# Moving the first state group's B/C row splitting from VectorE to GpSimd, with reordered start-up matmuls, copies and scans

A Trainium2 kernel in raw Bass, reviewed for correctness before it was run.

## The reference

~~~python
import numpy as np
import jax
import jax.numpy as jnp
def _softmax(x, axis=-1):
    return jax.nn.softmax(x, axis=axis)
def _gelu(x):
    return jax.nn.gelu(x, approximate=True)
def _silu(x):
    return jax.nn.silu(x)
def _sigmoid(x):
    return jax.nn.sigmoid(x)
def _layernorm(x, axis=-1, eps=1e-05):
    m = jnp.mean(x, axis=axis, keepdims=True)
    v = jnp.var(x, axis=axis, keepdims=True)
    return (x - m) / jnp.sqrt(v + eps)
def _scatter_add(tgt, idx, src, axis=0):
    return tgt.at[idx].add(src)
def _segment_sum(src, seg, n):
    return jax.ops.segment_sum(src, seg, n)
kernel_name = 'mk_conv_attn_hybrid_d2_conv_nhwc256_r4_ff904c'
def setup_inputs(seed: int=0):
    np.random.seed(seed)
    _w = jnp.asarray
    def _rec_inputs():
        import jax
        import jax.numpy as jnp
        _gk = jax.random.key(seed)
        x = -0.0005207 + 1.001 * jax.random.normal(jax.random.fold_in(_gk, 1), (2, 16, 16, 64), jnp.float32)
        return x
    x = _rec_inputs()
    def _L0_conv_setup():
        import jax, jax.numpy as jnp
        import numpy as np
        B, H, W = (2, 16, 16)
        D_MODEL, D_STATE, DT_RANK = (64, 16, 16)
        D_INNER = 2 * D_MODEL
        def _selective_scan(u, delta, A, Bm, Cm, Dv):
            def step(h, inp):
                dt, bt, ct, ut = inp
                h = jnp.exp(dt[..., None] * A) * h + (dt * ut)[..., None] * bt[:, None, :]
                return (h, jnp.einsum('bdn,bn->bd', h, ct))
            h0 = jnp.zeros(u.shape[:2] + (A.shape[1],), u.dtype)
            xs = (jnp.moveaxis(delta, 2, 0), jnp.moveaxis(Bm, 2, 0), jnp.moveaxis(Cm, 2, 0), jnp.moveaxis(u, 2, 0))
            _, ys = jax.lax.scan(step, h0, xs)
            return jnp.moveaxis(ys, 0, 2) + Dv[None, :, None] * u
        def _forward(x, in_proj_w, conv_w, conv_b, xproj_w, dt_w, dt_b, A_logs, Ds, out_proj_w):
            b, h, w, _ = x.shape
            n, r = (D_STATE, DT_RANK)
            l = h * w
            xz = x @ in_proj_w
            xi, z = jnp.split(xz, 2, axis=-1)
            xc = jnp.transpose(xi, (0, 3, 1, 2))
            xc = jax.lax.conv_general_dilated(xc, conv_w, (1, 1), ((1, 1), (1, 1)), dimension_numbers=('NCHW', 'OIHW', 'NCHW'))
            xc = jax.nn.silu(xc + conv_b[None, :, None, None])
            x_dbl = jnp.einsum('bchw,oc->bohw', xc, xproj_w)
            half = x_dbl.shape[1] // 2
            hw_flat = x_dbl[:, :half].reshape(b, half, l)
            wh_flat = jnp.transpose(x_dbl[:, half:], (0, 1, 3, 2)).reshape(b, half, l)
            def split_params(flat):
                dts, bc = (flat[:, :2 * r], flat[:, 2 * r:])
                return ((dts[:, :r], dts[:, r:]), (bc[:, :n], bc[:, n:2 * n]), (bc[:, 2 * n:3 * n], bc[:, 3 * n:]))
            (hd1, hd2), (hb1, hb2), (hc1, hc2) = split_params(hw_flat)
            (wd1, wd2), (wb1, wb2), (wc1, wc2) = split_params(wh_flat)
            hw_x = xc.reshape(b, -1, l)
            wh_x = jnp.transpose(xc, (0, 1, 3, 2)).reshape(b, -1, l)
            xs = jnp.stack([hw_x, hw_x[:, ::-1], wh_x, wh_x[:, ::-1]])
            dt_stack = jnp.stack([hd1, hd2, wd1, wd2])
            Bst = jnp.stack([hb1, hb2, wb1, wb2])
            Cst = jnp.stack([hc1, hc2, wc1, wc2])
            dts = jnp.einsum('kbrl,kdr->kbdl', dt_stack, dt_w)
            delta = jax.nn.softplus(dts + dt_b[:, None, :, None])
            A = -jnp.exp(A_logs)
            ys = jax.vmap(_selective_scan)(xs, delta, A, Bst, Cst, Ds)
            y = ys.sum(0)
            y = jnp.transpose(y, (0, 2, 1)).reshape(b, h, w, -1)
            y = y * jax.nn.silu(z)
            return y @ out_proj_w
        key = jax.random.key(seed)
        ks = jax.random.split(key, 8)
        f = lambda k, shape, s=0.02: jax.random.normal(k, shape, dtype=jnp.float32) * s
        x = jax.random.normal(ks[0], (B, H, W, D_MODEL), dtype=jnp.float32)
        in_proj_w = f(ks[1], (D_MODEL, 2 * D_INNER))
        conv_w = f(ks[2], (D_INNER, D_INNER, 3, 3))
        conv_b = jnp.zeros((D_INNER,), jnp.float32)
        xproj_w = f(ks[3], (4 * (DT_RANK + 2 * D_STATE), D_INNER))
        std = DT_RANK ** (-0.5)
        dt_w = jax.random.uniform(ks[4], (4, D_INNER, DT_RANK), jnp.float32, -std, std)
        dt = jnp.exp(jax.random.uniform(ks[5], (4, D_INNER), jnp.float32) * (np.log(0.1) - np.log(0.001)) + np.log(0.001)).clip(0.0001)
        dt_b = dt + jnp.log(-jnp.expm1(-dt))
        A_logs = jnp.log(jnp.tile(jnp.arange(1, D_STATE + 1, dtype=jnp.float32)[None, None, :], (4, D_INNER, 1)))
        Ds = jnp.ones((4, D_INNER), jnp.float32)
        out_proj_w = f(ks[6], (D_INNER, D_MODEL))
        return dict(x=x, in_proj_w=in_proj_w, conv_w=conv_w, conv_b=conv_b, xproj_w=xproj_w, dt_w=dt_w, dt_b=dt_b, A_logs=A_logs, Ds=Ds, out_proj_w=out_proj_w)
    _L0_conv_all = _L0_conv_setup()
    _L0_conv_in = {k: v for k, v in _L0_conv_all.items() if k in ('in_proj_w', 'conv_w', 'conv_b', 'xproj_w', 'dt_w', 'dt_b', 'A_logs', 'Ds', 'out_proj_w')}
    del _L0_conv_all
    def _L1_attn_setup():
        import jax, jax.numpy as jnp
        import numpy as np
        W = 3
        key = jax.random.key(seed)
        ks = jax.random.split(key, 7)
        B, N, D = (8, 1024, 64)
        s = 1.0 / np.sqrt(D)
        return {'x': jax.random.normal(ks[0], (B, N, D), jnp.float32), 'Wq': jax.random.normal(ks[1], (D, D), jnp.float32) * s, 'bq': jax.random.normal(ks[2], (D,), jnp.float32) * 0.01, 'Wk': jax.random.normal(ks[3], (D, D), jnp.float32) * s, 'bk': jax.random.normal(ks[4], (D,), jnp.float32) * 0.01, 'Wv': jax.random.normal(ks[5], (D, D), jnp.float32) * s, 'bv': jax.random.normal(ks[6], (D,), jnp.float32) * 0.01}
    _L1_attn_all = _L1_attn_setup()
    _L1_attn_in = {k: v for k, v in _L1_attn_all.items() if k in ('Wq', 'bq', 'Wk', 'bk', 'Wv', 'bv')}
    del _L1_attn_all
    def _L1_ffn_setup():
        import jax, jax.numpy as jnp
        import numpy as np
        N_EXPERTS = 8
        TOP_K = 2
        key = jax.random.key(seed)
        ks = jax.random.split(key, 5)
        B, T, C, E, H = (8, 512, 64, 8, 682)
        scale = 1.0 / np.sqrt(C)
        return {'x': jax.random.normal(ks[0], (B, T, C), dtype=jnp.float32), 'router_w': jax.random.normal(ks[1], (E, C), dtype=jnp.float32) * scale, 'w1': jax.random.normal(ks[2], (E, H, C), dtype=jnp.float32) * scale, 'w2': jax.random.normal(ks[3], (E, C, H), dtype=jnp.float32) * (1.0 / np.sqrt(H)), 'w3': jax.random.normal(ks[4], (E, H, C), dtype=jnp.float32) * scale}
    _L1_ffn_all = _L1_ffn_setup()
    _L1_ffn_in = {k: v for k, v in _L1_ffn_all.items() if k in ('router_w', 'w1', 'w2', 'w3')}
    del _L1_ffn_all
    return {'x': x, 'L0_conv_in_proj_w': _L0_conv_in['in_proj_w'], 'L0_conv_conv_w': _L0_conv_in['conv_w'], 'L0_conv_conv_b': _L0_conv_in['conv_b'], 'L0_conv_xproj_w': _L0_conv_in['xproj_w'], 'L0_conv_dt_w': _L0_conv_in['dt_w'], 'L0_conv_dt_b': _L0_conv_in['dt_b'], 'L0_conv_A_logs': _L0_conv_in['A_logs'], 'L0_conv_Ds': _L0_conv_in['Ds'], 'L0_conv_out_proj_w': _L0_conv_in['out_proj_w'], 'L1_attn_Wq': _L1_attn_in['Wq'], 'L1_attn_bq': _L1_attn_in['bq'], 'L1_attn_Wk': _L1_attn_in['Wk'], 'L1_attn_bk': _L1_attn_in['bk'], 'L1_attn_Wv': _L1_attn_in['Wv'], 'L1_attn_bv': _L1_attn_in['bv'], 'L1_ffn_router_w': _L1_ffn_in['router_w'], 'L1_ffn_w1': _L1_ffn_in['w1'], 'L1_ffn_w2': _L1_ffn_in['w2'], 'L1_ffn_w3': _L1_ffn_in['w3']}
def reference(x, L0_conv_in_proj_w, L0_conv_conv_w, L0_conv_conv_b, L0_conv_xproj_w, L0_conv_dt_w, L0_conv_dt_b, L0_conv_A_logs, L0_conv_Ds, L0_conv_out_proj_w, L1_attn_Wq, L1_attn_bq, L1_attn_Wk, L1_attn_bk, L1_attn_Wv, L1_attn_bv, L1_ffn_router_w, L1_ffn_w1, L1_ffn_w2, L1_ffn_w3):
    import jax
    import jax.numpy as jnp
    def _L0_conv_ref(x, in_proj_w, conv_w, conv_b, xproj_w, dt_w, dt_b, A_logs, Ds, out_proj_w):
        import jax, jax.numpy as jnp
        import numpy as np
        B, H, W = (2, 16, 16)
        D_MODEL, D_STATE, DT_RANK = (64, 16, 16)
        D_INNER = 2 * D_MODEL
        def _selective_scan(u, delta, A, Bm, Cm, Dv):
            def step(h, inp):
                dt, bt, ct, ut = inp
                h = jnp.exp(dt[..., None] * A) * h + (dt * ut)[..., None] * bt[:, None, :]
                return (h, jnp.einsum('bdn,bn->bd', h, ct))
            h0 = jnp.zeros(u.shape[:2] + (A.shape[1],), u.dtype)
            xs = (jnp.moveaxis(delta, 2, 0), jnp.moveaxis(Bm, 2, 0), jnp.moveaxis(Cm, 2, 0), jnp.moveaxis(u, 2, 0))
            _, ys = jax.lax.scan(step, h0, xs)
            return jnp.moveaxis(ys, 0, 2) + Dv[None, :, None] * u
        def _forward(x, in_proj_w, conv_w, conv_b, xproj_w, dt_w, dt_b, A_logs, Ds, out_proj_w):
            b, h, w, _ = x.shape
            n, r = (D_STATE, DT_RANK)
            l = h * w
            xz = x @ in_proj_w
            xi, z = jnp.split(xz, 2, axis=-1)
            xc = jnp.transpose(xi, (0, 3, 1, 2))
            xc = jax.lax.conv_general_dilated(xc, conv_w, (1, 1), ((1, 1), (1, 1)), dimension_numbers=('NCHW', 'OIHW', 'NCHW'))
            xc = jax.nn.silu(xc + conv_b[None, :, None, None])
            x_dbl = jnp.einsum('bchw,oc->bohw', xc, xproj_w)
            half = x_dbl.shape[1] // 2
            hw_flat = x_dbl[:, :half].reshape(b, half, l)
            wh_flat = jnp.transpose(x_dbl[:, half:], (0, 1, 3, 2)).reshape(b, half, l)
            def split_params(flat):
                dts, bc = (flat[:, :2 * r], flat[:, 2 * r:])
                return ((dts[:, :r], dts[:, r:]), (bc[:, :n], bc[:, n:2 * n]), (bc[:, 2 * n:3 * n], bc[:, 3 * n:]))
            (hd1, hd2), (hb1, hb2), (hc1, hc2) = split_params(hw_flat)
            (wd1, wd2), (wb1, wb2), (wc1, wc2) = split_params(wh_flat)
            hw_x = xc.reshape(b, -1, l)
            wh_x = jnp.transpose(xc, (0, 1, 3, 2)).reshape(b, -1, l)
            xs = jnp.stack([hw_x, hw_x[:, ::-1], wh_x, wh_x[:, ::-1]])
            dt_stack = jnp.stack([hd1, hd2, wd1, wd2])
            Bst = jnp.stack([hb1, hb2, wb1, wb2])
            Cst = jnp.stack([hc1, hc2, wc1, wc2])
            dts = jnp.einsum('kbrl,kdr->kbdl', dt_stack, dt_w)
            delta = jax.nn.softplus(dts + dt_b[:, None, :, None])
            A = -jnp.exp(A_logs)
            ys = jax.vmap(_selective_scan)(xs, delta, A, Bst, Cst, Ds)
            y = ys.sum(0)
            y = jnp.transpose(y, (0, 2, 1)).reshape(b, h, w, -1)
            y = y * jax.nn.silu(z)
            return y @ out_proj_w
        return _forward(x, in_proj_w, conv_w, conv_b, xproj_w, dt_w, dt_b, A_logs, Ds, out_proj_w)
    def _L1_attn_ref(x, Wq, bq, Wk, bk, Wv, bv):
        import jax, jax.numpy as jnp
        import numpy as np
        W = 3
        B, N, D = x.shape
        scale = jnp.asarray(np.sqrt(D), x.dtype)
        Q = x @ Wq.T + bq
        K = x @ Wk.T + bk
        V = x @ Wv.T + bv
        offsets = jnp.arange(-W, W + 1)
        pos = jnp.arange(N)[:, None] + offsets[None, :]
        valid = (pos >= 0) & (pos < N)
        idx = jnp.clip(pos, 0, N - 1)
        Kw = K[:, idx]
        Vw = V[:, idx]
        scores = jnp.einsum('bnd,bnwd->bnw', Q, Kw) / scale
        scores = jnp.where(valid[None], scores, jnp.asarray(-jnp.inf, scores.dtype))
        probs = jax.nn.softmax(scores, axis=-1)
        return jnp.einsum('bnw,bnwd->bnd', probs, Vw)
    def _L1_ffn_ref(x, router_w, w1, w2, w3):
        import jax, jax.numpy as jnp
        import numpy as np
        N_EXPERTS = 8
        TOP_K = 2
        B, T, C = x.shape
        flat = x.reshape(-1, C)
        logits = flat @ router_w.T
        probs = jax.nn.softmax(logits, axis=-1)
        topk_probs, topk_idx = jax.lax.top_k(probs, TOP_K)
        topk_probs = topk_probs / (jnp.sum(topk_probs, axis=-1, keepdims=True) + 1e-09)
        onehot = jax.nn.one_hot(topk_idx, N_EXPERTS, dtype=flat.dtype)
        gates = jnp.einsum('nk,nke->ne', topk_probs, onehot)
        h1 = jnp.einsum('nc,ehc->neh', flat, w1)
        h3 = jnp.einsum('nc,ehc->neh', flat, w3)
        h = jax.nn.silu(h1) * h3
        y = jnp.einsum('neh,ech->nec', h, w2)
        out = jnp.einsum('ne,nec->nc', gates, y)
        return out.reshape(B, T, C)
    def _gn(v, G=32, eps=1e-05):
        B_, H_, W_, C_ = v.shape
        g = v.reshape(B_, H_, W_, G, C_ // G)
        m = jnp.mean(g, axis=(1, 2, 4), keepdims=True)
        s = jnp.var(g, axis=(1, 2, 4), keepdims=True)
        return ((g - m) / jnp.sqrt(s + eps)).reshape(v.shape)
    def _ln_c(v, eps=1e-06):
        m = jnp.mean(v, axis=-1, keepdims=True)
        s = jnp.var(v, axis=-1, keepdims=True)
        return (v - m) / jnp.sqrt(s + eps)
    def _ln_t(v, eps=1e-05):
        m = jnp.mean(v, axis=-1, keepdims=True)
        s = jnp.var(v, axis=-1, keepdims=True)
        return (v - m) / jnp.sqrt(s + eps)
    def _to_tokens(v):
        B_, H_, W_, C_ = v.shape
        return v.reshape(B_, H_ * W_, C_)
    def _from_tokens(t, like):
        return t.reshape(like.shape)
    x = x + _L0_conv_ref(_gn(x), L0_conv_in_proj_w, L0_conv_conv_w, L0_conv_conv_b, L0_conv_xproj_w, L0_conv_dt_w, L0_conv_dt_b, L0_conv_A_logs, L0_conv_Ds, L0_conv_out_proj_w)
    t = _to_tokens(x)
    t = t + _L1_attn_ref(_ln_t(t), L1_attn_Wq, L1_attn_bq, L1_attn_Wk, L1_attn_bk, L1_attn_Wv, L1_attn_bv)
    t = t + _L1_ffn_ref(_ln_t(t), L1_ffn_router_w, L1_ffn_w1, L1_ffn_w2, L1_ffn_w3)
    x = _from_tokens(t, x)
    return x
_drawn_inputs = setup_inputs
def setup_inputs(seed=0):
    import zlib
    import numpy as np
    out = dict(_drawn_inputs(seed))
    spreads = {'L0_conv_conv_b': (0.0, 0.527), 'L0_conv_Ds': (1.0, 0.6)}
    factors = {'L0_conv_in_proj_w': 3.381,
     'L0_conv_conv_w': 3.506,
     'L0_conv_xproj_w': 8.0,
     'L0_conv_dt_w': 8.0,
     'L0_conv_dt_b': 8.0,
     'L0_conv_A_logs': 8.0,
     'L0_conv_out_proj_w': 3.843,
     'L1_attn_bq': 8.114,
     'L1_attn_bk': 64.0,
     'L1_attn_bv': 3.203}
    for name, (base, spread) in spreads.items():
        noise = np.random.default_rng([zlib.crc32(name.encode()), seed]).standard_normal(out[name].shape)
        drawn = base * np.exp(spread * noise) if base else spread * noise
        out[name] = jnp.asarray(drawn.astype(out[name].dtype))
    for name, factor in factors.items():
        out[name] = (out[name] * factor).astype(out[name].dtype)
    return out
~~~

## The kernel before

This version passed the check below.

Parts that the change does not touch are left out, as marked.

~~~python
import concourse.bass as bass
from concourse import mybir
from contextlib import ExitStack
FP32 = mybir.dt.float32
BF16 = mybir.dt.bfloat16
ALU = mybir.AluOpType
ACT = mybir.ActivationFunctionType
AX = mybir.AxisListType
B, H, W, C = 2, 16, 16, 64
L = H * W
T = B * L
P = 128
NT = T // P
D = 2 * C
N = 16
R = 16
K = 4
G = 32
E = 8
HID = 682
BODY = 4
LAG = 5
PAIRS = E // 2
STEPS = -(-2 * HID // P)
SHARED = HID // P
CUT = HID - SHARED * P
GROUPS = SHARED + 1
ORDER = [t for j in range(SHARED) for t in (j, SHARED + 1 + j)] + [SHARED]
TAPS = 9
WARM_UP = 6
FOLDS = 5
FOLD_PAIRS = 3
Z_AT = 3 * N + 6
GATED = 4 * BODY
QK_AT = 3 * N
DELTA_AT = 7
TIMES_AT = [9, N + 2, 2 * N + 2]
PROJECT_AT = [7, N + 2, 2 * N + 2]
TURN_AT = [1, N - 1, N + 12, 2 * N + 12]
SCALED = [11, 13, 15,
# ... lines 41 to 43 left out
SCALE_LEAD = 2
ROWS_FROM = 4
EARLY_PAIRS = 2
DIRECT = 3
ROWS = 6
REACH = 3
WIN = P + 4
NEG = -1.0e30
def hybrid_kernel(nc, x_grp, x_chan, x_tok, in_proj, conv_w, conv_b, xproj, dt_wb, a_logs, d_skip,
                  out_proj, w_qkv, w_router, w_up, w_down, out):
    ctx = ExitStack()
    with ctx:
        def sb(name, shape, dt=FP32):
            return ctx.enter_context(nc.sbuf_tensor(name, shape, dt))
        def sem(name):
            return ctx.enter_context(nc.semaphore(name))
        ps = ctx.enter_context(nc.psum_tensor("ps", [P, 8, 512], FP32))
# ... lines 61 to 96 left out
        zs = sb("zs", [D, T])
        u = sb("u", [D, K // 2, T])
        d_cross = sb("d_cross", [D, K // 2, D])
        bc = sb("bc", [3 * 2 * N, 2, T], BF16)
        minus = sb("minus", [3 * 2 * N, 2 * 3 * 2 * N], BF16)
        left = sb("left", [2 * 2 * N, T])
        delta = sb("delta", [D, K, T])
        du = sb("du", [D, 2, T])
        rings = sb("rings", [D, 4, BODY * T])
        da = rings[:, 0].rearrange("p (q b l) -> p q b l", q=BODY, b=B)
        hs, cs, hc = (rings[:, r].rearrange("p (q t) -> p q t", q=BODY) for r in (1, 2, 3))
        gated = rings[:].rearrange("p r (q t) -> p (r q) t", q=BODY)
        b_tok = sb("b_tok", [P, NT, 2, 2 * N])
        du_tok = sb("du_tok", [P, 2, NT, D])
        scaled = sb("scaled", [P, 2, NT, D])
        cb = sb("cb", [2 * N, T])
        cr = sb("cr", [D, ROWS, T])
        c_rows = nc.dram_tensor("c_rows", (K, N, T), FP32, kind="Internal").ap()
        yg = sb("yg", [D, T])
        t1 = sb("t1", [P, NT, C])
        t2 = sb("t2", [P, NT, C])
        st = sb("st", [P, NT, 6])
        mv = sb("mv", [P, NT, 2])
        sd = sb("sd", [P, NT])
        rs = sb("rs", [P, NT])
        dm = sb("dm", [P, NT, C])
        tn = sb("tn", [P, NT, C])
        tn2 = sb("tn2", [P, NT, 2, C])
        tnT = sb("tnT", [C + 1, T])
        wqkT = sb("wqkT", [C, 2, C + 1])
        w_qk = sb("w_qk", [C + 1, C + 1])
# ... lines 128 to 168 left out
        xpT_ready, xpT_kept, comb_ready, comb_kept = (
            sem(n) for n in ("xpT_ready", "xpT_kept", "comb_ready", "comb_kept"))
        left_ready, last_weighted = sem("left_ready"), sem("last_weighted")
        da_zero = sem("da_zero")
        sd_ready, mr_ready, mrc_ready, mrc_copied, xn_ready = (
# ... lines 174 to 229 left out
        BANK_XP, BANK_C, BANK_Y = 2, 4, 6
        BANKS_DT = (7, 4, 5, 2)
        BANK_TURN = 4
        BANKS_IN = (0, 1, 3, 7)
        BANK_XPT, BANK_COMB = 3, 4
        BANK_WINT, BANKS_FOLD, BANK_FILL = 6, (0, 5), 2
        BANK_WARM = 4
        PRM_IN = 16 * 4
        BANK_H, BANK_O = 0, 6
        @block.sync
        def _(sp):
# ... lines 241 to 278 left out
            for k in range(K):
                sp.wait_ge(rows_kept, k + 1)
                sp.dma_start(c_rows[k], cb[N:2 * N]).then_inc(rows_out, 16)
                sp.wait_ge(rows_out, 16 * (k + 1))
                for n in range(max(k * N, ROWS_FROM), (k + 1) * N):
# ... lines 284 to 295 left out
        def _(pool):
# ... lines 297 to 300 left out
            def wait_steps():
                pool.wait_ge(pool_step, done[0])
            step(nc.gpsimd.memset(sel_grp[:], 0.0))
            step(nc.gpsimd.memset(ident[:], 0.0))
            step(nc.gpsimd.memset(sel_row[:], 0.0))
            step(nc.gpsimd.memset(flip[:], 0.0))
            step(nc.gpsimd.memset(minus[:], 0.0))
            wait_steps()
            step(nc.gpsimd.affine_select(out=sel_grp[:], in_=sel_grp[:], compare_op=ALU.not_equal, fill=1.0,
                                         base=0, pattern=[[-G, B], [0, 2], [-1, G], [0, 2]], channel_multiplier=1))
            step(nc.gpsimd.affine_select(out=ident[:], in_=ident[:], compare_op=ALU.not_equal, fill=1.0,
                                         base=0, pattern=[[-1, P]], channel_multiplier=1))
            step(nc.gpsimd.affine_select(out=flip[:], in_=flip[:], compare_op=ALU.not_equal, fill=1.0,
                                         base=1 - D, pattern=[[1, D]], channel_multiplier=1))
            for part in range(3):
                wait_steps()
                step(nc.gpsimd.affine_select(out=sel_row[:], in_=sel_row[:], compare_op=ALU.not_equal, fill=1.0,
                                             base=-2 * N * part, pattern=[[-1, 2 * N]], channel_multiplier=1))
            wait_steps()
            step(nc.gpsimd.affine_select(out=minus[:], in_=minus[:], compare_op=ALU.not_equal, fill=-1.0,
                                         base=0, pattern=[[0, 2], [-1, 6 * N]], channel_multiplier=1))
            wait_steps()
            step(nc.gpsimd.affine_select(out=minus[:], in_=minus[:], compare_op=ALU.is_ge, fill=0.0,
                                         base=-2 * N, pattern=[[-2 * N, 2], [0, 6 * N]], channel_multiplier=1))
            pool.wait_ge(xp_in, 16)
            for k in range(K):
                half, odd = k // 2, k % 2
                for col, row in [(0, 2 * R + N * odd), (N, 2 * R + 2 * N + N * odd)]:
                    for copy in range(3):
                        at = col + 2 * N * copy
                        step(nc.gpsimd.tensor_copy(w_rep[:, k, at:at + N], w_xp[:, half, row:row + N]))
            step(nc.gpsimd.memset(band[:], 0.0))
            step(nc.gpsimd.iota(rank[:], pattern=[[-1, E]], base=E, channel_multiplier=0,
                                allow_small_or_imprecise_dtypes=True))
            for sign in (1, -1):
                wait_steps()
                step(nc.gpsimd.affine_select(out=band[:], in_=band[:], compare_op=ALU.is_ge, fill=NEG, base=REACH,
                                             pattern=[[sign * (L - WIN - P), 2], [sign, WIN]], channel_multiplier=-sign))
            step(nc.gpsimd.memset(pr[:], 0.0))
            step(nc.gpsimd.memset(eps[:], 1e-5))
            def times_u(k):
                pool.wait_ge(delta_ready, k + 1)
                pool.wait_ge(turned_ready, 1)
                nc.gpsimd.tensor_tensor(du[:, k % 2, :], delta[:, k, :], u[:, k // 2, :], ALU.mult).then_inc(du_ready, 1)
            def body(k, i):
                for q in range(BODY):
                    n = k * N + BODY * i + q
                    if n == K * N - 1:
                        break
                    wait(pool, scanned, n + 1)
                    if n >= ROWS_FROM:
                        pool.wait_ge(row_in[row_slot(n)], row_loads(n))
                    elif q % 2 == 0:
                        pool.wait_ge(c_kept, q // 2 + 1)
                    wait(pool, summed, n - BODY + 1)
                    nc.gpsimd.tensor_tensor(hc[:, q], hs[:, q], cr[:, row_slot(n)] if n >= ROWS_FROM else cs[:, q], ALU.mult).then_inc(weighted, 1)
                    if n in TIMES_AT:
                        times_u(k + 1)
            def by_columns(ap, inner):
                return ap.rearrange(f"p (b {inner}) -> p b w h", b=B, h=H, w=W)
            pool.wait_ge(u_ready, 1)
            nc.gpsimd.tensor_copy(by_columns(u[:, 1, :], "w h"), by_columns(u[:, 0, :], "h w")).then_inc(turned_ready, 1)
            times_u(0)
            pool.wait_ge(left_ready, 1)
            nc.gpsimd.tensor_copy(bc[0:4 * N, 0, :], left[:]).then_inc(part_kept, 1)
            pool.wait_ge(part_kept, 2)
            nc.gpsimd.tensor_tensor(bc[2 * N:4 * N, 0, :], left[2 * N:4 * N], bc[2 * N:4 * N, 0, :], ALU.subtract).then_inc(part_kept, 1)
            pool.wait_ge(part_kept, 3)
            states_loop(body)
        @block.scalar
        def _(act):
            act.dma_start(w_in[:], in_proj).then_inc(win_in, 16)
            act.wait_ge(dt_zero, 1)
            for odd in range(2):
                act.dma_start(w_dt[odd * R:(odd + 1) * R].rearrange("r (h o) d -> r h o d", o=2)[:, :, odd],
                              dt_wb[0:R].rearrange("r (h o) d -> r h o d", o=2)[:, :, odd]).then_inc(dt_in, 16)
            nc.scalar.preload_act_table_set("sqrt_and_others")
            act.wait_ge(dve_step, 3)
            nc.scalar.activation(sd_g[:], mr_g[:, 1:2], ACT.Sqrt).then_inc(sd_ready, 1)
            act.wait_ge(winT_ready, 1)
            nc.scalar.activation(w_inT[:], ps[:, BANK_WINT, 0:C], ACT.Copy).then_inc(winT_kept, 1)
            nc.scalar.preload_act_table_set("exp_and_others")
            act.wait_ge(fold_ready, 1)
            nc.scalar.activation(w_fold[:, 0:FOLD_PAIRS].rearrange("p j o -> p (j o)"), ps[:, BANKS_FOLD[0], 0:FOLD_PAIRS * D],
                                 ACT.Copy).then_inc(fold_kept, 1)
            act.wait_ge(xpT_ready, K // 2)
            nc.scalar.activation(w_xpT[:].rearrange("r h c -> r (h c)"), ps[0:2 * R, BANK_XPT, 0:K // 2 * D], ACT.Copy).then_inc(xpT_kept, 1)
            act.wait_ge(fold_ready, 2)
            nc.scalar.activation(w_fold[:, FOLD_PAIRS], ps[:, BANKS_FOLD[1], 0:D], ACT.Copy).then_inc(fold_kept, 1)
            nc.scalar.activation(w_fold[0:C, FOLD_PAIRS + 1], ps[0:C, BANKS_FOLD[1], D:2 * D], ACT.Copy).then_inc(fold_kept, 1)
            act.wait_ge(prm_in, PRM_IN)
            nc.scalar.activation(of_odd(a_exp[:], 0), of_odd(a_log[:], 0), ACT.Exp).then_inc(aexp_ready, 1)
            nc.scalar.preload_act_table_set("silu_and_others")
            act.wait_ge(conv_ready, 1)
            nc.scalar.activation(u[:, 0, :], ps[:, 2, :], ACT.Silu, bias=b_conv[:]).then_inc(u_ready, 1)
            def keep_rows(k):
                act.wait_ge(proj_ready, k + 1)
                wait(act, rows_out, 16 * k)
                nc.scalar.activation(cb[:], ps[0:2 * N, BANK_XP, :], ACT.Copy).then_inc(rows_kept, 1)
            def keep_part(k, part):
                if part == 0:
                    keep_rows(k)
                else:
                    act.wait_ge(rest_ready, 2 * (k - 1) + part)
                nc.scalar.activation(bc[:, k % 2, :], ps[0:6 * N, BANK_XP, :], ACT.Copy).then_inc(part_kept, 1)
            def softplus(k):
                act.wait_ge(dt_ready, k + 1)
                nc.scalar.activation(delta[:, k, :], ps[:, BANKS_DT[k], :], ACT.Softplus, bias=b_dt[:, k:k + 1]).then_inc(delta_ready, 1)
            def scale_state(n):
                j, k = SCALED.index(n), n // N
                act.wait_ge(bt_kept, 1)
                act.wait_ge(dut_kept, k + 1)
                if j >= 2:
                    act.wait_ge(b_ready, SCALED[j - 2] + 1)
                for t in range(NT):
                    last = nc.scalar.activation(scaled[:, j % 2, t, :], du_tok[:, k % 2, t, :], ACT.Copy,
                                                scale=b_tok[:, t, k // 2, k % 2 * N + n % N:k % 2 * N + n % N + 1])
                last.then_inc(scaled_ready, 1)
            nc.scalar.preload_act_table_set("softplus")
            act.wait_ge(bdt_kept, 1)
            softplus(0)
            nc.scalar.preload_act_table_set("exp_and_others")
            def body(k, i):
                if i == 0:
                    act.wait_ge(delta_ready, k + 1)
                    act.wait_ge(aneg_ready, 1 + k % 2)
                for q in range(BODY):
                    n = k * N + BODY * i + q
                    wait(act, scanned, n - BODY + 1)
                    col = BODY * i + q
                    nc.scalar.activation(da[:, q, :, 1:L],
                                         delta[:, k, :].rearrange("p (b l) -> p b l", b=B)[:, :, 1:L], ACT.Exp,
                                         scale=a_neg[:, k * N + col:k * N + col + 1]).then_inc(da_ready, 1)
                    if n == 0:
                        act.wait_ge(left_ready, 1)
                        keep_rows(0)
                    if q % 2 and n < ROWS_FROM:
                        two = slice(q - 1, q + 1)
                        act.wait_ge(c_ready, q // 2 + 1)
                        nc.scalar.activation(cs[:, two], ps[:, BANK_C:BANK_C + 2, :], ACT.Copy).then_inc(c_kept, 1)
                    if n - 1 in TURN_AT:
                        j = TURN_AT.index(n - 1)
                        act.wait_ge(dut_ready, j + 1)
                        nc.scalar.activation(du_tok[:, j % 2].rearrange("p t d -> p (t d)"), ps[:, BANK_TURN if j else BANK_XP, :],
                                             ACT.Copy).then_inc(dut_kept, 1)
                    elif n == 4:
                        act.wait_ge(bt_ready, 2)
                        nc.scalar.activation(b_tok[:].rearrange("p t h n -> p (t h n)"), ps[:, BANK_XP, 0:NT * 4 * N],
                                             ACT.Copy).then_inc(bt_kept, 1)
                    for k_next, first in zip(range(1, K), PROJECT_AT):
                        if n - first in (1, 3, 5):
                            keep_part(k_next, (n - first) // 2)
                    if n + SCALE_LEAD in SCALED:
                        scale_state(n + SCALE_LEAD)
                    if n == 3:
# ... lines 456 to 462 left out
                    if n == QK_AT + 1:
                        act.wait_ge(wqkT_ready, 2)
                        nc.scalar.activation(wqkT[:].rearrange("d j c -> d (j c)"), ps[0:C, BANK_XP, 0:2 * (C + 1)],
                                             ACT.Copy).then_inc(wqkT_kept, 1)
                    elif n == QK_AT + 3:
                        act.wait_ge(wqk_ready, 1)
                        nc.scalar.activation(w_qk[:], ps[0:C + 1, BANK_XP, 2 * P:2 * P + C + 1], ACT.Copy,
                                             scale=C ** -0.5).then_inc(wqk_kept, 1)
            act.wait_ge(da_zero, 1)
            states_loop(body)
            nc.scalar.preload_act_table_set("silu_and_others")
            act.wait_ge(z_ready, 1)
            nc.scalar.activation(zs[:], ps[:, BANK_XP, :], ACT.Silu).then_inc(z_done, 1)
            nc.scalar.preload_act_table_set("sqrt_and_others")
            act.wait_ge(var_ready, NT)
            nc.scalar.activation(sd[:], mv[:, :, 1], ACT.Sqrt, bias=eps[:]).then_inc(sdt_ready, 1)
            nc.scalar.preload_act_table_set("exp_and_others")
            act.wait_ge(tnT_ready, 2)
            nc.scalar.activation(tnT[0:C, L:T], ps[0:C, 3, 0:L], ACT.Copy).then_inc(tnT_kept_a, 1)
            act.wait_ge(qk_ready, 2)
            nc.scalar.activation(qk[:, L:T], ps[0:C + 1, 2, 0:L], ACT.Copy).then_inc(qk_kept_a, 1)
            for t in range(NT):
                act.wait_ge(mx_ready, t // 2 + 1)
                first = (t % 2) * (L - WIN)
                nc.scalar.activation(pr[:, t, first:first + WIN], ps[:, 5 + t // 2, (t % 2) * WIN:(t % 2 + 1) * WIN], ACT.Exp,
                                     bias=nm[:, t:t + 1]).then_inc(pr_ready, 1)
            act.wait_ge(prT_ready, NT)
            nc.scalar.activation(prT[:, NT - 1], ps[:, NT - 1, 0:2 * P], ACT.Copy).then_inc(prT_kept_a, 1)
            nc.scalar.preload_act_table_set("sqrt_and_others")
            act.wait_ge(var_ready, 2 * NT)
            nc.scalar.activation(sd[:], mv[:, :, 1], ACT.Sqrt, bias=eps[:]).then_inc(sdt_ready, 1)
            nc.scalar.preload_act_table_set("silu_and_others")
            act.wait_ge(fT_ready, 2)
            nc.scalar.activation(fd[:, L:T], ps[:, 7, 0:L], ACT.Copy).then_inc(fd_kept_a, 1)
            def keep_pair(pair):
                act.wait_ge(down_done, GROUPS * (pair + 1))
                wait(act, yT_ready, pair)
                nc.scalar.activation(ysb[:], ps[:, BANK_O + pair % 2, :], ACT.Copy).then_inc(y_kept, 1)
            for pair in range(PAIRS):
                for s in range(STEPS):
                    S = STEPS * pair + s
# ... lines 504 to 517 left out
            for t in range(NT):
                nc.scalar.activation(ysb[:, t * P:(t + 1) * P], ps[:, BANK_O + (PAIRS - 1) % 2, t * P:(t + 1) * P],
                                     ACT.Copy).then_inc(y_piece, 1)
        @block.vector
        def _(dve):
# ... lines 523 to 544 left out
            def rows_of_17(b):
                at = xc[:, b * L:b * L + 1]
                return bass.AP(tensor=at.tensor, offset=at.offset, ap=[[T + 1, 2 * C], [W, H], [1, W + 1]])
            for b in range(B):
                nc.vector.tensor_scalar(x_col[:, b, 1:H + 1, 0:W + 1], rows_of_17(b), mr_c[:, b, 0:1], mr_c[:, b, 1:2],
                                        ALU.subtract, ALU.mult).then_inc(col_set, 1)
            dve.wait_ge(col_set, B)
            nc.vector.memset(x_col[0:C, :, 1:H + 1, 0:1], 0.0).then_inc(xn_ready, 1)
            nc.vector.memset(x_col[C:2 * C, :, 1:H + 1, W:W + 1], 0.0).then_inc(xn_ready, 1)
            for b in range(B):
                for copy in range(2):
                    half, first = slice(copy * C, (copy + 1) * C), b * L + 1 - copy
                    last = nc.vector.tensor_scalar(x_row[half, b, 1 - copy:1 - copy + H, 1:W + 1],
                                                   xc[half, first:first + L].rearrange("p (h w) -> p h w", h=H),
                                                   mr_c[half, b, 0:1], mr_c[half, b, 1:2], ALU.subtract, ALU.mult)
                last.then_inc(xrow_ready, 1)
            nc.vector.memset(wdn[:, :, SHARED:SHARED + 2, :], 0.0).then_inc(shared_zero, 1)
# ... lines 562 to 576 left out
            def step(ins):
                done[0] += 1
                ins.then_inc(dve_step, 1)
                return done[0]
            def body(k, i):
                if i == 0:
                    dve.wait_ge(du_ready, k + 1)
                def times_b(q):
                    n = k * N + BODY * i + q
                    if n in SCALED:
                        return
                    dve.wait_ge(b_ready, n + 1)
                    nc.vector.tensor_tensor(driven(q), driven(q), du[:, k % 2, :], ALU.mult).then_inc(b_used, 1)
                def scan(q):
                    n = k * N + BODY * i + q
                    dve.wait_ge(da_ready, n + 1)
                    if n in SCALED:
                        dve.wait_ge(b_ready, n + 1)
                    else:
                        dve.wait_ge(b_used, n + 1 - sum(m < n for m in SCALED))
                    wait(dve, weighted, n - BODY + 1)
                    nc.vector.tensor_tensor_scan(hs[:, q, :], da[:, q].rearrange("p b l -> p (b l)"),
                                                 driven(q), 0.0, ALU.mult, ALU.add).then_inc(scanned, 1)
                if k == 0 and i == 1:
                    dve.wait_ge(aexp_ready, 2)
                    nc.vector.tensor_scalar(of_odd(a_neg[:], 1), of_odd(a_exp[:], 1), -1.0, None, ALU.mult).then_inc(aneg_ready, 1)
                times_b(0)
                for q in range(1, BODY):
                    times_b(q)
                    scan(q - 1)
                scan(BODY - 1)
            dve.wait_ge(aexp_ready, 1)
            nc.vector.tensor_scalar(of_odd(a_neg[:], 0), of_odd(a_exp[:], 0), -1.0, None, ALU.mult).then_inc(aneg_ready, 1)
            dve.wait_ge(bT_ready, 1)
            nc.vector.tensor_copy(b_dt[:], ps[:, BANK_Y, 0:K]).then_inc(bdt_kept, 1)
            dve.wait_ge(comb_ready, 2)
            keep_comb(1)
            dve.wait_ge(flip_ready, 1)
            nc.vector.tensor_copy(of_odd(a_log[:], 1), of_odd(ps[:, BANK_Y, 0:K * N], 1)).then_inc(odd_kept, 1)
            nc.vector.tensor_copy(b_dt[:, 1::2], ps[:, BANK_Y, K * N + 1:K * N + K:2]).then_inc(odd_kept, 1)
            dve.wait_ge(proj_ready, 1)
            nc.vector.tensor_copy(bc[:, 0, :], ps[0:6 * N, BANK_XP, :]).then_inc(part_kept, 1)
            dve.wait_ge(part_kept, 1)
            nc.vector.tensor_tensor(left[:], ps[0:4 * N, BANK_XP, :], bc[0:4 * N, 0, :], ALU.subtract).then_inc(left_ready, 1)
            states_loop(body)
            dve.wait_ge(scanned, K * N)
            dve.wait_ge(row_in[row_slot(K * N - 1)], row_loads(K * N - 1))
            dve.wait_ge(summed, K * N - BODY)
            nc.vector.tensor_tensor(hc[:, BODY - 1], hs[:, BODY - 1], cr[:, row_slot(K * N - 1)], ALU.mult).then_inc(last_weighted, 1)
            dve.wait_ge(y_ready, 1)
            dve.wait_ge(z_done, 1)
            for b in range(B):
                one = slice(b * L, (b + 1) * L)
                nc.vector.tensor_tensor(yg[:, one], ps[:, BANK_Y, one], zs[:, one], ALU.mult).then_inc(yg_ready, 1)
            dve.wait_ge(xt_in, 16)
            def over(ap, n):
                return ap.unsqueeze(2).broadcast_to([P, ap.shape[1], n])
            def statistics(src, t):
                return step(nc.vector.bn_stats(st[:, t, :], src[:, t, :]))
            def layer_norm(src, turn, last):
                dve.wait_ge(dve_step, last)
# ... lines 638 to 640 left out
                dve.wait_ge(var_ready, NT * turn)
                chain(nc.vector.tensor_tensor(dm[:], src[:], over(mv[:, :, 0], C), ALU.subtract))
                dve.wait_ge(sdt_ready, turn)
                chain(nc.vector.reciprocal(rs[:], sd[:]))
                for b in range(B):
                    two = slice(2 * b, 2 * b + 2)
                    if turn == 1:
                        normed = nc.vector.tensor_tensor(tn[:, two], dm[:, two], rs[:, two].unsqueeze(2).broadcast_to([P, 2, C]),
                                                         ALU.mult)
                    else:
                        normed = nc.vector.tensor_tensor(
                            tn2[:, two], dm[:, two].unsqueeze(2).broadcast_to([P, 2, 2, C]),
                            rs[:, two].unsqueeze(2).unsqueeze(3).broadcast_to([P, 2, 2, C]), ALU.mult)
                    normed.then_inc(tn_ready, 1)
            for b in range(B):
                two = slice(2 * b, 2 * b + 2)
                dve.wait_ge(op_ready, b + 1)
                chain(nc.vector.tensor_tensor(t1[:, two], xt[:, two], ps[:, b, 0:2 * C].rearrange("p (t c) -> p t c", t=2), ALU.add))
                for t in (2 * b, 2 * b + 1):
                    last = statistics(t1, t)
# ... lines 661 to 675 left out
            for b in range(B):
                two = slice(2 * b, 2 * b + 2)
                o_b = ps[:, (4, 7)[b], 0:2 * (C + 1)].rearrange("p (t c) -> p t c", t=2)
                dve.wait_ge(o_ready, b + 1)
# ... lines 680 to 691 left out
            def router_max():
                lps = ps[:, 7, 0:NT * E].rearrange("p (t e) -> p t e", t=NT)
                dve.wait_ge(lo_ready, NT)
                chain(nc.vector.tensor_reduce(g1[:], lps, AX.X, ALU.max))
                nc.vector.tensor_tensor(lo[:], lps, over(g1[:], E), ALU.subtract).then_inc(lsub_ready, 1)
            ranks = rank[:].unsqueeze(1).broadcast_to([P, NT, E])
            def softmax():
# ... lines 699 to 740 left out
            for pair in range(PAIRS):
                for s in range(STEPS):
                    S = STEPS * pair + s
# ... lines 744 to 769 left out
        def _(pe):
# ... lines 771 to 792 left out
            fold(BANKS_FOLD[0], 0, slice(0, TAPS, 3), FOLD_PAIRS)
            fold(BANKS_FOLD[0], 1, slice(1, TAPS, 3), FOLD_PAIRS).then_inc(fold_ready, 1)
            pe.wait_ge(xp_in, 16)
            for half in range(K // 2):
                nc.tensor.transpose(ps[0:2 * R, BANK_XPT, half * D:(half + 1) * D], w_xp[:, half, 0:2 * R], ident[:]).then_inc(xpT_ready, 1)
            pe.wait_ge(conv2_in, 16)
            fold(BANKS_FOLD[1], 0, slice(2, TAPS, 6), 2)
            fold(BANKS_FOLD[1], 1, slice(5, 6), 1).then_inc(fold_ready, 1)
            pe.wait_ge(dt_in, 32)
            pe.wait_ge(xpT_kept, 1)
# ... lines 803 to 819 left out
            def take_off(k, part):
                pe.wait_ge(part_kept, 3 * k + part)
                nc.tensor.matmul(ps[0:6 * N, BANK_XP, :], minus[:, 6 * N * (part - 1):6 * N * part],
                                 bc[:, k % 2, :], start=False, stop=True, skip_group_check=True).then_inc(rest_ready, 1)
            def dt_product(k):
                nc.tensor.matmul(ps[:, BANKS_DT[k], :], w_comb[:, k, :], u[:, k // 2, :], start=True,
# ... lines 826 to 842 left out
            def b_by_token(half):
                pe.wait_ge(dut_kept, 1)
                for t in range(NT):
                    at = (2 * t + half) * 2 * N
                    last = nc.tensor.matmul(ps[:, BANK_XP, at:at + 2 * N], u[:, half, t * P:(t + 1) * P],
                                            w_xp[:, half, 2 * R:2 * R + 2 * N], start=True, stop=True)
                last.then_inc(bt_ready, 1)
            def turn_du(k):
                pe.wait_ge(du_ready, k + 1)
                for t in range(NT):
                    last = nc.tensor.transpose(ps[:, BANK_TURN if k else BANK_XP, t * P:(t + 1) * P], du[:, k % 2, t * P:(t + 1) * P],
                                               ident[:])
                last.then_inc(dut_ready, 1)
            def spread_b(k, n):
                nc.tensor.matmul(driven(n % BODY), sel_row[:, n % N:n % N + 1].broadcast_to([6 * N, D]), bc[:, k % 2, :],
                                 start=True, stop=True).then_inc(b_ready, 1)
            def body(k, i):
                if i == 0 and k:
                    pe.wait_ge(part_kept, 3 * (k + 1))
                for q in range(BODY):
                    n = k * N + BODY * i + q
                    if n >= BODY:
# ... lines 865 to 867 left out
                        else:
                            spread_b(k, n)
                    if n == 2:
                        pe.wait_ge(c_kept, 1)
                        for p in (q, q + 1):
                            last = nc.tensor.matmul(ps[:, BANK_C + p % 2, :],
                                                    sel_row[:, N + BODY * i + p:N + BODY * i + p + 1].broadcast_to([6 * N, D]),
                                                    bc[:, k % 2, :], start=True, stop=True)
                        last.then_inc(c_ready, 1)
                    if n >= LAG:
                        sum_state(q - LAG, n - LAG)
                    if n in TURN_AT:
                        j = TURN_AT.index(n)
                        if j == 0:
                            pe.wait_ge(rows_kept, 1)
                            pe.wait_ge(left_ready, 1)
                        else:
                            pe.wait_ge(dut_kept, j)
                            pe.wait_ge(delta_ready, 2)
                        turn_du(j)
                    elif n == 2:
                        pe.wait_ge(odd_kept, 2)
                        skip(0)
                    elif n == 3:
                        pe.wait_ge(turned_ready, 1)
                        for half in range(K // 2):
                            b_by_token(half)
                    elif n == 4:
                        skip(1)
                    elif n in PROJECT_AT:
                        pe.wait_ge(delta_ready, 4)
                        project(1 + PROJECT_AT.index(n))
                    elif n - 2 in PROJECT_AT:
                        take_off(1 + PROJECT_AT.index(n - 2), 1)
                    elif n - 4 in PROJECT_AT:
                        take_off(1 + PROJECT_AT.index(n - 4), 2)
                    elif n == 5:
                        pe.wait_ge(c_kept, 2)
                        dt_product(1)
                        dt_product(2)
                    elif n == 6:
                        pe.wait_ge(bt_kept, 1)
                        dt_product(3)
                    elif n == QK_AT:
                        transpose_qk()
                    elif n == QK_AT + 2:
                        merge_qk()
                    elif n == Z_AT:
                        pe.wait_ge(wqk_kept, 1)
                        nc.tensor.matmul(ps[:, BANK_XP, :], w_in[:, D:2 * D], x_col[0:C, :, 1:1 + H, 1:1 + W], start=True,
                                         stop=True).then_inc(z_ready, 1)
            def transpose_qk():
                pe.wait_ge(part_kept, 3 * K)
                pe.wait_ge(qkv_in, 32)
                for j in range(2):
                    nc.tensor.transpose(ps[0:C, BANK_XP, j * (C + 1):(j + 1) * (C + 1)], wqkv[:, j, :],
                                        ident[0:C + 1, 0:C + 1]).then_inc(wqkT_ready, 1)
            def merge_qk():
                pe.wait_ge(wqkT_kept, 1)
                nc.tensor.matmul(ps[0:C + 1, BANK_XP, 2 * P:2 * P + C + 1], wqkT[:, 0, :], wqkT[:, 1, :], start=True,
                                 stop=True).then_inc(wqk_ready, 1)
            pe.wait_ge(u_ready, 1)
            def direct(bank, column):
                return nc.tensor.matmul(ps[:, bank, :], w_rep[:, 0, column:column + 1].broadcast_to([D, D]), u[:, 0, :],
                                        start=True, stop=True)
            pe.wait_ge(comb_kept, 2)
            pe.wait_ge(mrc_copied, 1)
            dt_product(0)
            pe.wait_ge(bdt_kept, 1)
            pe.wait_ge(pool_step, 8)
            nc.tensor.matmul(ps[:, BANK_Y, 0:K * N], flip[:], a_log[:], start=True, stop=True)
            nc.tensor.matmul(ps[:, BANK_Y, K * N:K * N + K], flip[:], b_dt[:], start=True, stop=True).then_inc(flip_ready, 1)
            pe.wait_ge(pool_step, 13 + 6 * K)
            project(0)
            pe.wait_ge(comb_kept, 4)
            pe.wait_ge(bdt_kept, 1)
            for n in range(DIRECT):
                direct(BANKS_IN[n], n).then_inc(b_ready, 1)
                if n == 1:
                    for p in range(2):
                        last = direct(BANK_C + p, N + p)
                    last.then_inc(c_ready, 1)
            pe.wait_ge(part_kept, 3)
            pe.wait_ge(delta_ready, 1)
            spread_b(0, DIRECT)
            pe.wait_ge(diag_ready, K // 2)
            states_loop(body)
            for n in range(K * N - LAG, K * N):
                sum_state(n, n)
            keep_warm(3)
            pe.wait_ge(out_in, 16)
            for b in range(B):
                pe.wait_ge(yg_ready, b + 1)
                for t in (2 * b, 2 * b + 1):
                    last = nc.tensor.matmul(ps[:, b, (t % 2) * C:(t % 2 + 1) * C], yg[:, t * P:(t + 1) * P], w_out[:], start=True,
                                            stop=True)
                last.then_inc(op_ready, 1)
            for b in range(B):
                nc.tensor.matmul(ps[:, 5 + b, 0:2 * WIN], ident[:], band[:].rearrange("p t l -> p (t l)"), start=True,
                                 stop=True)
# ... lines 968 to 1022 left out
            def ups(pair, s):
                S = STEPS * pair + s
# ... lines 1025 to 1071 left out
def kernel(**inputs):
# ... lines 1073 to 1099 left out
    for name, a in laid.items():
        a = _np.ascontiguousarray(a)
        arrays[f"{name}_dram"] = a
        args.append(nc.dram_tensor(f"{name}_dram", a.shape, _mybir.dt.from_np(a.dtype), kind="ExternalInput").ap())
    args.append(nc.dram_tensor("out_dram", (P, NT, C), _mybir.dt.float32, kind="ExternalOutput").ap())
# ... lines 1105 to 1108 left out
~~~

## The change

The change shortens the path into the first selective scan. ScalarE now evacuates all 96 projected rows into a wider `cb`. GpSimd forms the bf16 residual `left` from that SBUF copy, so VectorE can go straight to the scans. The fourth B broadcast moves behind the first `du` transpose, the first C broadcasts move behind the three direct B broadcasts, and the first four multiplies and scans are interleaved to match the times at which their inputs arrive.

~~~diff
--- before.py
+++ after.py
@@ -108,9 +108,9 @@
         gated = rings[:].rearrange("p r (q t) -> p (r q) t", q=BODY)
         b_tok = sb("b_tok", [P, NT, 2, 2 * N])
         du_tok = sb("du_tok", [P, 2, NT, D])
         scaled = sb("scaled", [P, 2, NT, D])
-        cb = sb("cb", [2 * N, T])
+        cb = sb("cb", [3 * 2 * N, T])
         cr = sb("cr", [D, ROWS, T])
         c_rows = nc.dram_tensor("c_rows", (K, N, T), FP32, kind="Internal").ap()
         yg = sb("yg", [D, T])
         t1 = sb("t1", [P, NT, C])
@@ -360,8 +360,11 @@
                 return ap.rearrange(f"p (b {inner}) -> p b w h", b=B, h=H, w=W)
             pool.wait_ge(u_ready, 1)
             nc.gpsimd.tensor_copy(by_columns(u[:, 1, :], "w h"), by_columns(u[:, 0, :], "h w")).then_inc(turned_ready, 1)
             times_u(0)
+            pool.wait_ge(part_kept, 1)
+            pool.wait_ge(rows_kept, 1)
+            nc.gpsimd.tensor_tensor(left[:], cb[0:4 * N], bc[0:4 * N, 0, :], ALU.subtract).then_inc(left_ready, 1)
             pool.wait_ge(left_ready, 1)
             nc.gpsimd.tensor_copy(bc[0:4 * N, 0, :], left[:]).then_inc(part_kept, 1)
             pool.wait_ge(part_kept, 2)
             nc.gpsimd.tensor_tensor(bc[2 * N:4 * N, 0, :], left[2 * N:4 * N], bc[2 * N:4 * N, 0, :], ALU.subtract).then_inc(part_kept, 1)
@@ -395,9 +398,9 @@
             nc.scalar.activation(u[:, 0, :], ps[:, 2, :], ACT.Silu, bias=b_conv[:]).then_inc(u_ready, 1)
             def keep_rows(k):
                 act.wait_ge(proj_ready, k + 1)
                 wait(act, rows_out, 16 * k)
-                nc.scalar.activation(cb[:], ps[0:2 * N, BANK_XP, :], ACT.Copy).then_inc(rows_kept, 1)
+                nc.scalar.activation(cb[:], ps[0:6 * N, BANK_XP, :], ACT.Copy).then_inc(rows_kept, 1)
             def keep_part(k, part):
                 if part == 0:
                     keep_rows(k)
                 else:
@@ -431,14 +434,13 @@
                     nc.scalar.activation(da[:, q, :, 1:L],
                                          delta[:, k, :].rearrange("p (b l) -> p b l", b=B)[:, :, 1:L], ACT.Exp,
                                          scale=a_neg[:, k * N + col:k * N + col + 1]).then_inc(da_ready, 1)
                     if n == 0:
-                        act.wait_ge(left_ready, 1)
                         keep_rows(0)
-                    if q % 2 and n < ROWS_FROM:
-                        two = slice(q - 1, q + 1)
-                        act.wait_ge(c_ready, q // 2 + 1)
-                        nc.scalar.activation(cs[:, two], ps[:, BANK_C:BANK_C + 2, :], ACT.Copy).then_inc(c_kept, 1)
+                    elif n in (2, 3):
+                        first = 2 * (n - 2)
+                        act.wait_ge(c_ready, n - 1)
+                        nc.scalar.activation(cs[:, first:first + 2], ps[:, BANK_C:BANK_C + 2, :], ACT.Copy).then_inc(c_kept, 1)
                     if n - 1 in TURN_AT:
                         j = TURN_AT.index(n - 1)
                         act.wait_ge(dut_ready, j + 1)
                         nc.scalar.activation(du_tok[:, j % 2].rearrange("p t d -> p (t d)"), ps[:, BANK_TURN if j else BANK_XP, :],
@@ -599,8 +601,18 @@
                                                  driven(q), 0.0, ALU.mult, ALU.add).then_inc(scanned, 1)
                 if k == 0 and i == 1:
                     dve.wait_ge(aexp_ready, 2)
                     nc.vector.tensor_scalar(of_odd(a_neg[:], 1), of_odd(a_exp[:], 1), -1.0, None, ALU.mult).then_inc(aneg_ready, 1)
+                if k == 0 and i == 0:
+                    times_b(0)
+                    scan(0)
+                    times_b(1)
+                    times_b(2)
+                    scan(1)
+                    scan(2)
+                    times_b(3)
+                    scan(3)
+                    return
                 times_b(0)
                 for q in range(1, BODY):
                     times_b(q)
                     scan(q - 1)
@@ -615,10 +627,8 @@
             nc.vector.tensor_copy(of_odd(a_log[:], 1), of_odd(ps[:, BANK_Y, 0:K * N], 1)).then_inc(odd_kept, 1)
             nc.vector.tensor_copy(b_dt[:, 1::2], ps[:, BANK_Y, K * N + 1:K * N + K:2]).then_inc(odd_kept, 1)
             dve.wait_ge(proj_ready, 1)
             nc.vector.tensor_copy(bc[:, 0, :], ps[0:6 * N, BANK_XP, :]).then_inc(part_kept, 1)
-            dve.wait_ge(part_kept, 1)
-            nc.vector.tensor_tensor(left[:], ps[0:4 * N, BANK_XP, :], bc[0:4 * N, 0, :], ALU.subtract).then_inc(left_ready, 1)
             states_loop(body)
             dve.wait_ge(scanned, K * N)
             dve.wait_ge(row_in[row_slot(K * N - 1)], row_loads(K * N - 1))
             dve.wait_ge(summed, K * N - BODY)
@@ -879,13 +889,17 @@
                     if n in TURN_AT:
                         j = TURN_AT.index(n)
                         if j == 0:
                             pe.wait_ge(rows_kept, 1)
-                            pe.wait_ge(left_ready, 1)
+                            pe.wait_ge(part_kept, 1)
                         else:
                             pe.wait_ge(dut_kept, j)
                             pe.wait_ge(delta_ready, 2)
                         turn_du(j)
+                        if j == 0:
+                            pe.wait_ge(part_kept, 3)
+                            pe.wait_ge(delta_ready, 1)
+                            spread_b(0, DIRECT)
                     elif n == 2:
                         pe.wait_ge(odd_kept, 2)
                         skip(0)
                     elif n == 3:
@@ -942,15 +956,11 @@
             pe.wait_ge(comb_kept, 4)
             pe.wait_ge(bdt_kept, 1)
             for n in range(DIRECT):
                 direct(BANKS_IN[n], n).then_inc(b_ready, 1)
-                if n == 1:
-                    for p in range(2):
-                        last = direct(BANK_C + p, N + p)
-                    last.then_inc(c_ready, 1)
-            pe.wait_ge(part_kept, 3)
-            pe.wait_ge(delta_ready, 1)
-            spread_b(0, DIRECT)
+            for p in range(2):
+                last = direct(BANK_C + p, N + p)
+            last.then_inc(c_ready, 1)
             pe.wait_ge(diag_ready, K // 2)
             states_loop(body)
             for n in range(K * N - LAG, K * N):
                 sum_state(n, n)
~~~

## The check

The check is the build for the chip, then a run in the instruction-level simulator with its race detector on. The run must end, and the outputs must be finite and agree with the reference within bounds. The ways it can end:

A. it passes
B. a data race: two accesses to the same memory (SBUF, PSUM or DRAM) that nothing orders, a PSUM bank conflict among them
C. a semaphore race: a wait that different increments can meet, or an increment or clear that is not ordered with a wait and can change what the wait sees
D. deadlock or hang: instructions wait on each other for ever, whether the build finds the cycle, the simulator stops, or the run times out
E. NaN or inf turns up in an output or on the way
F. wrong values: finite, but they differ from the reference by more than the check allows
G. a read of memory that was never written or still holds another tile's data, or an access out of bounds
H. the build refuses the kernel: no space, an operand or instruction that the hardware rules do not allow, or a check of the builder such as low-precision accumulation
I. the chip stops the program with an error

## The review, before the run

**PSUM bank 2 (`BANK_XP`), group k = 0: least trusted.**
- `project(0)` writes it on TensorE and signals `proj_ready`.
- VectorE waits `proj_ready` 1 and runs `nc.vector.tensor_copy(bc[:, 0, :], ps[0:6 * N, BANK_XP, :])`.
- ScalarE, after `da` for n = 0, runs `keep_rows(0)`. Its waits are `proj_ready` 1 and `wait(act, rows_out, 0)`. It then reads `ps[0:6 * N, BANK_XP, :]`.

The old body had `act.wait_ge(left_ready, 1)` before `keep_rows(0)`. That put the ScalarE read after both VectorE reads of the bank. ScalarE used nothing from `left` there, so keeping the two engines apart on the bank was the wait's visible effect. It is gone, and no `act.wait_ge(part_kept, 1)` replaces it.

Other paths between the two reads:
- ScalarE's `aneg_ready` and `bdt_kept` waits concern VectorE work that precedes the `bc` copy.
- VectorE waits for `aexp_ready`, `bdt_kept`'s inputs, `comb_ready`, `flip_ready` and `proj_ready`. None is raised after `keep_rows(0)`.
- TensorE's `rows_kept` and `part_kept` waits at n = 1 order its next write after both reads. They do not order the reads with each other.

Both reads cover partitions 0–95 of one bank, which is three shared quadrants. The Trainium skill's page "PSUM — Partial Sum Buffer" counts ScalarE-read against VectorE-read on one bank and quadrant as a collision. The table load and `da` for n = 0 may in practice delay ScalarE past the copy, but that is timing, not order. A detector limited to pairs with a write would miss it; one that follows the bank rule reports it.

**`cb`.**
- ScalarE writes it, SP's DMA reads rows 16–31, and GpSimd now reads rows 0–63 after `rows_kept` 1.
- The rewrite in `keep_rows(1)` waits `rows_out` 16 and `proj_ready` 2.
- TensorE issues `project(1)` at n = 7, after waiting `part_kept` 3 at n = 1. GpSimd raises that count after its `cb` read. Ordered.
- Going from 32 to 96 partitions adds no bytes per partition.

**`left` and `bc` slot 0.** GpSimd waits `part_kept` 1 and `rows_kept` 1 before the subtract, `left_ready` 1 before overwriting `bc[0:4 * N]`, and `part_kept` 2 before the second residual. These waits also cover the separate GpSimd cores. Counts go 1, 2, 3 in a chain; the next increment comes only after `project(1)`.

**`b_ready`.** Three direct products give 3, and `spread_b(0, DIRECT)` at n = 1 gives 4. It waits `part_kept` 3 and `delta_ready` 1, so bank 7 is free of `softplus(0)`. The VectorE `times_b(3)` waits 4.

**`c_ready` and `c_kept`.** The direct C pair gives `c_ready` 1. ScalarE at n = 2 waits 1 and writes `cs[0:2]`. TensorE at n = 2 waits `c_kept` 1 and refills banks 4 and 5. ScalarE at n = 3 waits 2. GpSimd's waits at q = 0 and q = 2 still match.

**Deadlock.** ScalarE meets no `scanned` wait before n = 4. `keep_rows(0)` itself waits only for `proj_ready`. `part_kept` 3 needs VectorE's copy, ScalarE's copy and GpSimd work, none of which needs TensorE past the prologue. ScalarE copies C at n = 2 before it waits `dut_ready`, while TensorE has issued `turn_du(0)` at n = 1. No cycle was found.

**Scan order.** The sequence is 0; 1, 2; scans 1 and 2; 3; scan 3. The `b_used` waits 1 to 4 each follow their multiply. n = 0..3 are not in `SCALED`, and each `driven(q)` is a different bank.

**Numerics.** `cb` is an fp32 copy of the same PSUM values, so the three-part split is unchanged. All 96 rows were already read by VectorE, so no unwritten rows are read.

Chances: A 0.35, B 0.55, C 0.02, D 0.03, E 0.01, F 0.02, G 0.01, H 0.01, I 0.00.

Forecast: B

## The result

The version failed with a data race.

~~~text
PsumBankConflict: PSUM bank conflict (core 0): Activation READ(ps) and the earlier DVE READ(ps) both use PSUM bank 2, partitions 0-31, and nothing orders them: the earlier instruction is DVE instruction #36 and engine Activation is only synchronized with DVE instructions through #31. Two engines may not access one 2048-byte PSUM bank within the same 32-partition quadrant at the same time, reads included and whether or not their bytes overlap (here partitions 0-95 on DVE and 0-95 on Activation): the bank is one single-ported RAM per partition and the hardware does not arbitrate. On trn2 the NEFF runs to completion and NRT reports TRAINIUM_NC_ERROR_TYPE_PSUM_COLLISION (NRT_EXEC_COMPLETED_WITH_ERR, code 1004), a colliding read can return corrupted data and a colliding Activation or DVE write is mostly dropped; measured for every pairing of a PE write, an Activation read or write and a DVE read or write in one block, clean across quadrants and across banks. Order the two with a semaphore wait, or put them on different banks. (neuron-cc's scheduler fences such pairs, in a pass concourse does not run; Tile serializes the accesses to each PSUM bank.)
Prior Instruction I-1202 : DVE TensorCopy wait:S[proj_ready]>=1 out=[dt.bfloat16@bc_set:[[1024, 96], [1, 512]]] in=[dt.float32@ps_set+1024:[[4096, 96], [1, 512]]]  update:S[part_kept]++1
Current Instruction I-601 : ACT Activation wait:S[proj_ready]>=1 out=[dt.float32@cb_set:[[512, 96], [1, 512]]] in=[dt.float32@ps_set+1024:[[4096, 96], [1, 512]], 0, 1, 0] func=ActivationFunctionType.Copy  update:S[rows_kept]++1
~~~

## The repair

A later version passed the same check. Against the failing version:

~~~diff
--- before.py
+++ after.py
@@ -429,18 +429,19 @@
                     act.wait_ge(aneg_ready, 1 + k % 2)
                 for q in range(BODY):
                     n = k * N + BODY * i + q
                     wait(act, scanned, n - BODY + 1)
                     col = BODY * i + q
                     nc.scalar.activation(da[:, q, :, 1:L],
                                          delta[:, k, :].rearrange("p (b l) -> p b l", b=B)[:, :, 1:L], ACT.Exp,
                                          scale=a_neg[:, k * N + col:k * N + col + 1]).then_inc(da_ready, 1)
                     if n == 0:
+                        act.wait_ge(part_kept, 1)
                         keep_rows(0)
                     elif n in (2, 3):
                         first = 2 * (n - 2)
                         act.wait_ge(c_ready, n - 1)
                         nc.scalar.activation(cs[:, first:first + 2], ps[:, BANK_C:BANK_C + 2, :], ACT.Copy).then_inc(c_kept, 1)
                     if n - 1 in TURN_AT:
                         j = TURN_AT.index(n - 1)
                         act.wait_ge(dut_ready, j + 1)
                         nc.scalar.activation(du_tok[:, j % 2].rearrange("p t d -> p (t d)"), ps[:, BANK_TURN if j else BANK_XP, :],
~~~

## Why

**The fault.** Two engines read PSUM bank 2 (`BANK_XP`) for group k = 0, and nothing orders them.

- VectorE runs `nc.vector.tensor_copy(bc[:, 0, :], ps[0:6 * N, BANK_XP, :])` and then raises `part_kept`.
- ScalarE, in trip n = 0, runs `nc.scalar.activation(cb[:], ps[0:6 * N, BANK_XP, :], ACT.Copy)` inside `keep_rows(0)` and then raises `rows_kept`.

Both wait only for `proj_ready` 1 on this bank, and the tool prints exactly that wait on both instructions. With N = 16 each covers partitions 0–95.

**What ordered them before.** ScalarE ran `act.wait_ge(left_ready, 1)` before `keep_rows(0)`. VectorE raised `left_ready` from its subtract, which also read bank 2 and came after its copy. ScalarE's read was therefore behind both VectorE reads, although ScalarE never used `left` in that step.

**Why the wait went.** The change moves the subtract to GpSimd, which first runs `pool.wait_ge(rows_kept, 1)`. In ScalarE's code the old wait stood before `keep_rows(0)`, the instruction that raises `rows_kept`. Had it stayed, ScalarE would wait for GpSimd's `left_ready` while GpSimd waited for ScalarE's `rows_kept`. The wait could not stay (that variant was not run), but its second job, keeping two engines off one bank, was not handed to another semaphore.

**The message.** ScalarE has waited for VectorE through `bdt_kept` and `aneg_ready`, both raised before the `bc` copy. That fits "only synchronized with DVE instructions through #31" while the copy is "#36". #31 is the `b_dt` copy that raises `bdt_kept`, the later of the two.

TensorE gained `pe.wait_ge(part_kept, 1)` beside its `rows_kept` wait. The pair puts `turn_du(0)`, TensorE's next write to the bank, after both reads. It does not order the reads with each other.

**The repair.** The one added line is `act.wait_ge(part_kept, 1)` before `keep_rows(0)`. The first increment of `part_kept` can only be VectorE's copy: GpSimd's first increment follows its own waits for `part_kept` 1 and `rows_kept` 1. So the wait means that the copy has completed, and ScalarE reads the bank afterwards.

This cures the conflict. It is a completion wait on the very instruction that the tool named, not a way around the check. It closes no cycle, because VectorE's copy needs nothing that ScalarE raises from `keep_rows(0)` onward. For k ≥ 1 both reads of the bank in `keep_part` are ScalarE's own, so the fault exists only at k = 0.

**What has no part in it.** The new scan order for the first four states, the moved `spread_b(0, DIRECT)`, the later C pair and the changed `cs` copies all stayed in the version that passed. Widening the `cb` read from 32 to 96 partitions adds two shared quadrants but does not create the fault: the old range, partitions 0–31, already overlaps the copy, and the message names that quadrant.

**Not settled.** The detector reports missing order. No run shows whether the two reads would overlap in time, or what the added wait costs.

## On a chip

Yes, if the two reads meet in time. The Trainium skill's page "PSUM — Partial Sum Buffer" reports, as measured on trn2, that a ScalarE read with a VectorE read on one bank and quadrant raises `PSUM_COLLISION`, ends with status 1004 and mostly returns wrong data. Whether these two reads would overlap on a chip is not shown, since the first `da` activation may happen to delay ScalarE.

## The review in hindsight

The review was right on the letter and on the place. The deciding step was to ask what the deleted wait had done besides its name: "ScalarE used nothing from `left` there, so keeping the two engines apart on the bank was the wait's visible effect." It then checked other paths between the two engines and, of TensorE's waits, found that "They do not order the reads with each other." It also named the missing line, `act.wait_ge(part_kept, 1)`, which is the repair.

One thing was left unsaid. The deletion was forced: with the subtract on GpSimd behind `rows_kept`, the old `left_ready` wait would have closed a cycle. Seeing that explains why a wait with a second purpose had to disappear in this change.

The review gave no reason for the 0.35 left on a pass; the doubt it stated about the check was whether the detector counts two reads. The PSUM rule it cited names reads against reads.

## What to carry to other kernels

When work moves from one engine to another and a semaphore wait is deleted, list everything that the wait ordered, not only the data its name suggests. In PSUM, two reads by ScalarE and VectorE of one bank and quadrant need an order just as a read and a write do. That two engines both wait for the same producer does not by itself order them with each other, and a third engine's later wait for both does not order them either.
